# A change to a kernel

A Trainium2 kernel in raw Bass. Each change is traced through the code before it is run; then its result is given, and at the end why.

## The inputs

From the reference program:

~~~python
kernel_name = 'mk_recurrent_d2_jaxref_r8_4ec2f4'
~~~

The reference program's inputs, by name, type and shape:

~~~text
L0_attn_x: float32 [16, 512, 128]
L0_attn_w_att_val: float32 [16, 8, 8]
L0_attn_wv_w: float32 [128, 128]
L0_attn_wv_b: float32 [128]
L0_attn_out_w: float32 [128, 128]
L0_attn_out_b: float32 [128]
L0_ffn_W1: float32 [8, 128, 512]
L0_ffn_W2: float32 [8, 512, 128]
L0_ffn_Wg: float32 [128, 8]
L0_ffn_bg: float32 [8]
L1_attn_wq: float32 [128, 128]
L1_attn_wk: float32 [128, 128]
L1_attn_wv: float32 [128, 128]
L1_attn_wgq: float32 [128, 64]
L1_attn_wgk: float32 [128, 64]
L1_attn_wgv: float32 [128, 64]
L1_attn_r_out_w: float32 [64, 128]
L1_attn_gate_local_w: float32 [16, 8]
L1_attn_gate_remote_w: float32 [16, 8]
L1_attn_w_out: float32 [128, 128]
L1_ffn_wqkv: float32 [2, 128, 1536]
L1_ffn_q_scale: float32 [2, 64]
L1_ffn_k_scale: float32 [2, 64]
L1_ffn_wo: float32 [2, 512, 128]
L1_ffn_ln_g: float32 [2, 128]
L1_ffn_ln_b: float32 [2, 128]
L1_ffn_w1: float32 [2, 128, 682]
L1_ffn_b1: float32 [2, 682]
L1_ffn_w2: float32 [2, 341, 128]
L1_ffn_b2: float32 [2, 128]
~~~

## The kernel

This version passes the check below. Parts that the changes do not touch are left out, as marked.

~~~python
import collections
from contextlib import ExitStack
import numpy as np
import concourse.bass as bass
from concourse import mybir
ALU = mybir.AluOpType
ACT = mybir.ActivationFunctionType
AX = mybir.AxisListType
F32 = mybir.dt.float32
BF16 = mybir.dt.bfloat16
I32 = mybir.dt.int32
P = 128
B, T, E = 16, 512, 128
# ... lines 14 to 17 left out
TILES = B * NT
# ... lines 19 to 139 left out
                   12.4, 12.6, 12.7, 12.8, 14, 14.3, 16.4, 16.5, 16.6, 16.8, 17.2, 17.4, 17.6, 17.8, 18, 18.1,
                   19.4, 19.7, 21.8, 21.9, 22, 22.2, 24.8, 25.1, 25.3, 27.2, 27.3, 27.4, 27.6, 30.2, 30.5,
                   30.7, 32.7, 33, 36.1, 41.5, 44.5, 53, 54, 56, 58, 64.5, 66, 66.2, 66.4, 66.6, 66.8, 66.9,
                   67, 71.4, 71.6, 71.8, 72, 72.2, 72.3, 72.4, 76, 76.2, 76.8, 77, 77.2, 77.4, 77.6, 77.7,
                   77.8, 79, 79.3, 81.4, 81.5, 81.6, 81.8, 82.2, 82.4, 82.6, 82.8, 83, 83.1, 84.4, 84.7, 86.8,
                   86.9, 87, 87.2, 89.8, 90.1, 90.3, 92.2, 92.3, 92.4, 92.6, 95.2, 95.5, 95.7, 97.7, 98, 101.1,
                   106.5),
                  (-115.212, -115.106, -114.535, -114.533, -113.713, -113.711, -113.621, -110.1, -109.796,
                   -109.694, -108.323, -107.106, -106.733, -102.61, -95.102, -94.622, -92.641, -88.903,
                   -85.757, -83.513, -82.72, -82.641, -82.485, -79.953, -78.87, -78.868, -77.623, -77.621,
                   -77.619, -77.617, -77.615, -74.819, -74.454, -73.417, -71.98, -68.873, -67.209, -63.736,
                   -62.859, -62.459, -60.451, -56.778, -55.302, -52.717, -51.917, -50.925, -50.923, -47.887,
                   -43.347, -42.229, -40.728, -34.463, -34.367, -32.086, -29.938, -26.971, -18.199, -17.849,
                   -16.623, -10.783, -7.891, -7.121, -6.619, -6.617, -6.049, -4.439, 0.568, 0.723, 0.725,
                   0.727, 1.015, 3.177, 7.556, 7.558, 7.697, 7.699, 7.701, 7.703, 8.159, 8.161, 8.978, 12.278,
                   13.801, 13.803, 13.805, 13.807, 13.809, 13.811, 13.857, 15.052, 15.094, 15.096, 17.223,
                   18.346, 18.632, 19.129, 20.149, 20.977, 27.315, 27.379, 27.381, 28.12, 31.113, 31.129,
                   32.903, 34.323, 34.918, 34.92, 34.922, 49.785, 50.092, 50.094, 52.408, 56.071, 56.379, 56.381)),
            "a": ((15.4, 16.6, 17.8, 19, 20.2, 21.4, 22.6, 23.8, 25, 26.2, 27.4, 28.6, 29.8, 31, 32.2, 33.4,
                   35.4, 35.6, 37.4, 38.6, 39.8, 41, 42.2, 43.4, 44.6, 45.8, 47, 48.2, 49.4, 50.6, 51.8, 53,
                   54.2, 55.4, 57.4, 57.6, 60.4, 61.6, 62.8, 64, 65.2, 66.4, 67.6, 68.8, 70, 71.2, 72.4, 73.6,
                   74.8, 76, 77.2, 78.4, 80.4, 80.6, 84.4, 85.6, 86.8, 88, 89.2, 90.4, 91.6, 92.8, 94, 95.2,
                   96.4, 97.6, 98.8, 100, 101.2, 102.4, 104.6, 108),
                  (-106.894, -106.892, -105.085, -104.422, -102.066, -101.672, -96.054, -95.86, -95.535,
                   -95.533, -95.531, -93.171, -89.496, -88.369, -83.289, -82.561, -79.565, -79.563, -74.738,
                   -74.178, -74.176, -74.174, -69.351, -69.349, -68.038, -66.233, -65.607, -65.605, -62.68,
                   -60.058, -58.365, -58.363, -56.606, -55.68, -52.295, -52.293, -48.274, -48.272, -48.27,
                   -47.493, -47.445, -45.178, -43.083, -42.838, -41.295, -40.811, -40.643, -40.641, -40.412,
                   -37.224, -36.394, -35.954, -33.776, -32.257, -28.331, -28.329, -27.739, -27.737, -27.629,
                   -27.627, -23.938, -23.936, -23.934, -23.756, -23.754, -23.725, -23.385, -22.194, -20.167,
                   -19.981, -17.46, -10.725)),
            "feed": ((6.175, 8.3, 8.55, 9.05, 9.55),
                     (-115.771, -101.743, -101.413, -101.195, -100.063)),
            "finish": ((11.2, 12.2),
                       (-83.744, -82.744))},
        "vector": {
            "gate": ((113, 113.2, 113.4),
                     (-6.844, -6.765, -4.766)),
            "b": ((0, 0.2, 0.5, 1.5, 2.6, 3, 3.2, 3.5, 5.1, 5.2, 5.3, 5.35, 7.1, 7.2, 7.3, 7.35, 9.1, 9.2, 9.3,
                   9.35, 9.95, 11.1, 11.2, 11.3, 11.35, 11.95, 13.1, 13.2, 13.3, 13.35, 13.95, 14.7, 15.1,
                   15.2, 15.3, 15.35, 15.95, 17.95, 19.95, 22, 22.5),
                  (-4.61, -2.692, -1.18, 6.034, 6.234, 7.206, 7.978, 12.14, 16.498, 20.236, 20.238, 21.707,
                   27.536, 29.874, 29.876, 30.716, 32.015, 36.665, 37.36, 37.532, 37.951, 41.63, 42.706,
                   42.708, 43.486, 43.488, 44.68, 50.376, 50.505, 50.507, 51.355, 51.625, 55.442, 55.695,
                   55.788, 55.79, 59.892, 62.993, 69.282, 69.504, 69.506)),
            "head": ((1, 1.2, 1.5, 6.2, 6.5, 6.6, 6.7, 6.8, 6.9, 16, 16.7, 17.4, 18.1, 18.8, 19.5, 20.2, 20.9,
                      21.6, 22.3, 23, 23.7, 24.4, 25.1, 25.8, 26.5, 28),
                     (2.38, 2.444, 6.902, 14.456, 14.944, 20.206, 21.587, 22.832, 38.114, 51.482, 59.432,
                      59.601, 60.689, 61.087, 61.934, 62.937, 63.513, 64.537, 64.539, 64.701, 64.703, 68.435,
                      68.437, 68.439, 68.441, 69.469)),
            "f": ((4, 4.5, 5, 9.4, 9.9, 10.4, 13.6, 13.9, 14.8, 15.3, 15.8, 19, 19.3, 20.2, 20.5, 20.7, 21.2,
                   24.4, 24.7, 25.6, 25.9, 29.8, 30.1, 31, 31.3, 36.4, 36.7, 43.8, 46, 47, 47.3, 55, 57, 59,
                   62.7, 69, 69.5, 70, 74.4, 74.9, 75.4, 78.6, 78.9, 79.8, 80.3, 80.8, 84, 84.3, 85.2, 85.5,
                   85.7, 86.2, 89.4, 89.7, 90.6, 90.9, 94.8, 95.1, 96, 96.3, 101.4, 101.7, 108.8),
                  (-103.069, -103.067, -102.94, -90.409, -88.457, -85.504, -84.132, -84.13, -78.883, -77.18,
                   -73.096, -69.63, -69.583, -67.173, -64.406, -62.671, -60.659, -59.765, -57.563, -55.291,
                   -52.989, -48.637, -47.142, -37.46, -36.672, -31.21, -29.171, -21.678, -21.339, -16.892,
                   -15.184, -15.182, -13.773, -12.186, -9.15, -2.27, 1.427, 1.429, 6.098, 7.263, 7.852, 12.21,
                   12.333, 13.671, 16.576, 21.377, 24.079, 26.48, 26.482, 27.809, 30.16, 30.785, 31.848, 31.85,
                   38.209, 40.833, 44.235, 44.458, 54.093, 54.095, 57.89, 58.789, 61.584)),
            "a": ((15, 16.2, 17.4, 18.6, 19.8, 21, 22.2, 23.4, 24.6, 25.8, 27, 28.2, 29.4, 30.6, 31.8, 33,
                   34.5, 36, 37, 38.2, 39.4, 40.6, 41.8, 43, 44.2, 45.4, 46.6, 47.8, 49, 50.2, 51.4, 52.6,
                   53.8, 55, 56.5, 58, 60, 61.2, 62.4, 63.6, 64.8, 66, 67.2, 68.4, 69.6, 70.8, 72, 73.2, 74.4,
                   75.6, 76.8, 78, 79.5, 81, 84, 85.2, 86.4, 87.6, 88.8, 90, 91.2, 92.4, 93.6, 94.8, 96, 97.2,
                   98.4, 99.6, 100.8, 102, 103.5, 105, 111),
                  (-107.739, -104.956, -104.737, -104.704, -103.368, -98.446, -97.197, -94.363, -92.301,
                   -92.299, -90.29, -88.753, -87.842, -85.763, -84.908, -84.377, -84.349, -75.791, -74.265,
                   -73.259, -73.257, -71.875, -70.52, -69.615, -68.244, -67.324, -66.881, -64.575, -63.057,
                   -61.725, -61.064, -59.198, -58.148, -57.481, -55.302, -52.792, -51.332, -51.33, -50.112,
                   -50.11, -49.914, -47.778, -46.709, -46.707, -42.817, -41.577, -37.827, -37.825, -37.127,
                   -36.918, -34.254, -33.436, -32.039, -28.999, -23.736, -23.734, -23.732, -23.705, -23.703,
                   -23.701, -23.034, -14.367, -12.764, -12.586, -12.584, -12.582, -12.58, -12.578, -12.576,
                   -12.574, -12.572, -12.57, -8.258)),
            "feed": ((6.55, 6.8, 7.1, 8.8, 9.3, 9.8, 10.725),
                     (-109.397, -107.821, -106.394, -101.193, -98.112, -97.142, -86.418)),
            "finish": ((13.2, 13.4, 13.6),
                       (-83.525, -83.388, -77.015))}}
B_AT = 5
LAYER = 65
LAYER_AT = 1
# ... lines 220 to 225 stand in the diff
TILE = 5.4
AT = {"sums": 3, "root": 4, "scale": 5.5, "turn": 10, "scores": 12, "top": 12.6, "exp": 13, "probs": 15.5, "values": 19, "back": 24.3,
      "wo": 26.2}
HEAD_SCALE = float(D0) ** -0.5
QK_SCALE = 8.0
def shape_constants():
    bf = mybir.dt.np(BF16)
    c = {"ident": np.eye(P, dtype=np.float32), "ident_bf": np.eye(P, dtype=np.float32).astype(bf)}
    c["tri"] = np.triu(np.ones((P, P), np.float32), 1).astype(bf)
    c["block_at"] = np.broadcast_to(np.arange(NBLK, dtype=np.float32) * SLOT, (P, NBLK))
    c["part_off"] = (np.arange(P, dtype=np.float32) - P)[:, None]
    c["ones_bf"] = np.ones((2, 8 * T), np.float32).astype(bf)
    q, k = np.arange(P)[:, None], np.arange(2 * WIN)[None, :]
    band = (k > q % WIN) & (k <= q % WIN + WIN)
    c["win"] = np.where(np.concatenate([band & ((q >= WIN) | (k >= WIN)), band], axis=1), 0.0, MASKED)
    q, k = np.arange(P)[:, None] % FW, np.arange(2 * FW)[None, :]
    band = (k >= q) & (k <= q + FW)
    first, rest = band & ((np.arange(P)[:, None] >= FW) | (k >= FW)), band
    own_first = np.where(np.arange(P)[:, None] < FW, (k + FW) % (2 * FW), k)
    c["band_q"] = np.where(np.concatenate([np.take_along_axis(b, own_first, 1) for b in (first, rest)], axis=1), 0.0, MASKED)
    t = np.arange(T).reshape(NT, P).T[:, :, None]
    lat = np.arange(NL)
    c["lat_q"] = np.where(lat[None, None, :] <= t // POOL, 0.0, MASKED).reshape(P, NT * NL)
    for n in ("win", "band_q", "lat_q"):
        c[n] = c[n].astype(np.float32).astype(bf)
    head = np.arange(P) // D0
    c["picks"] = np.stack([head % 2 == 0, head % 2 == 1, head % 4 < 2, head % 4 >= 2], axis=1).astype(np.float32)
    c["blocks"] = np.kron(np.eye(H0), np.ones((D0, 1))).astype(np.float32)
    half = np.arange(0, FD, 2, dtype=np.float32)
    freq = np.arange(T, dtype=np.float32)[:, None] * (1.0 / 10000.0 ** (half / FD)).astype(np.float32)
    freq = np.concatenate([freq, freq], axis=1)
    base = (half + 0.4 * FD) / (1.4 * FD)
    scale = base[None, :] ** ((np.arange(T) - T // 2) / float(FW // 2))[:, None]
    scale = np.concatenate([scale, scale], axis=1)
    sign = np.where(np.arange(FD) < FD // 2, -1.0, 1.0)
    rot = np.stack([np.cos(freq) * scale * QK_SCALE, np.sin(freq) * scale * sign * QK_SCALE,
                    np.cos(freq) / scale, np.sin(freq) / scale * sign])
    c["rotary"] = rot.reshape(4, NT, P, FD).transpose(2, 0, 1, 3).reshape(P, 4 * T // P * FD).astype(np.float32)
    return {n: np.ascontiguousarray(a) for n, a in c.items()}
def feed_slot(l, after):
    start, pace = FEED_AT[l]
    return start + pace * after
class Banks:
    def __init__(self, tiles, filled, plan):
        self.tiles, self.filled = tiles, filled
        self.number, self.outs = {}, {}
        count = collections.Counter()
        self.plan, self.taken = [product for product, _, _ in plan], 0
        for n, (product, engines, emptied) in enumerate(plan):
            assert product not in self.number, product
            self.number[product] = n
            count.update(emptied[e].num for e in engines)
            self.outs[product] = {e: (emptied[e], count[emptied[e].num]) for e in engines}
    def bank(self, product):
        return self.tiles[self.number[product] % len(self.tiles)]
    def made(self, product):
        return self.filled, self.number[product] + 1
    def brought(self, product, engine):
        return self.outs[product][engine]
    def take(self, pe, product):
        assert product == self.plan[self.taken], (product, self.plan[self.taken])
        self.taken += 1
        n = self.number[product] - len(self.tiles)
        for semaphore, value in self.outs[self.plan[n]].values() if n >= 0 else ():
            pe.wait_ge(semaphore, value)
        return self.bank(product)
    def full(self, eng, product):
        eng.wait_ge(*self.made(product))
        return self.bank(product)
class Stage:
    def __init__(self, banks, stage):
        self.banks, self.stage = banks, stage
    def made(self, product):
        return self.banks.made((self.stage, product))
    def brought(self, product, engine):
        return self.banks.brought((self.stage, product), engine)
    def take(self, pe, product):
        return self.banks.take(pe, (self.stage, product))
    def full(self, eng, product):
        return self.banks.full(eng, (self.stage, product))
# ... lines 306 to 325 left out
def mixer_kernel(nc, x_in, att_w, wv0T, wv0_b, wo0T, wo0_b, W12, Wg, bg, wq, wk, wv, wgq, wgk, wgv,
# ... lines 327 to 329 left out
    with ctx:
# ... lines 331 to 333 left out
        def sem(name):
            sems.append(ctx.enter_context(nc.semaphore(name)))
            return sems[-1]
# ... lines 337 to 347 left out
        wgq_s, wgk_s, wgv_s = (sb(n, [P, NL]) for n in ("wgq_s", "wgk_s", "wgv_s"))
        r_out_s = sb("r_out_s", [NL, E])
        gcol, gateW = sb("gcol", [P, 2]), sb("gateW", [P, 2, H0])
        wqkv_s, wo_s = sb("wqkv_s", [P, DEPTH, 3 * INNER]), sb("wo_s", [P, DEPTH, INNER // P, E])
        w1_s, w2_s = sb("w1_s", [P, DEPTH, 2 * HID]), sb("w2_s", [P, DEPTH, len(HC), E])
        b1_s, b2_s = sb("b1_s", [P, DEPTH, 2, len(HC)]), sb("b2_s", [P, DEPTH, E])
        lng_s, lnb_s = sb("lng_s", [P, DEPTH]), sb("lnb_s", [P, DEPTH])
        qks = sb("qks", [P, DEPTH, 2, FD])
        rotf = sb("rotf", [P, DEPTH, 4, NT, FD])
        x_a, x1_a, xn_a = sb("x_a", [P, NT, E]), sb("x1_a", [P, NT, E]), sb("xn_a", [P, NT, E])
        stats_a, mv_a, rs_a = sb("stats_a", [P, NT, 6]), sb("mv_a", [P, NT, 2]), sb("rs_a", [P, 2, NT])
        kq_a = sb("kq_a", [P, 2, T])
        RING = 2
        Kst_a, Qst_a = sb("Kst_a", [ROWS, RING, 4, T], BF16), sb("Qst_a", [ROWS, RING, 4, T], BF16)
        V_a = sb("V_a", [P, NT, H0, D0 + 1])
        nmax_a, mparts_a = sb("nmax_a", [P, G, NT, 4]), sb("mparts_a", [P, G, NT, 2, 4])
        mhi_a, mT_a = sb("mhi_a", [P, G, NT, 4], BF16), sb("mT_a", [8, 2, T], BF16)
        PR_A = 8
        prob_a = sb("prob_a", [P, PR_A, T])
        parts_a = prob_a[:, 0:3, :].rearrange("p a t -> p (a t)").bitcast(BF16).rearrange("p (w c t) -> p w c t", w=2, t=T)
        og_a, rden_a = sb("og_a", [P, T]), sb("rden_a", [P, NT, 4])
        otok_a, oT_a, s_a = xn_a, sb("oT_a", [P, T]), sb("s_a", [P, T])
        y_a, th_a = sb("y_a", [P, T]), oT_a
        pos, pos_row = sb("pos", [P, TILES], I32), sb("pos_row", [P, NT], I32)
        minus_half = sb("minus_half", [P, 2 * FH])
        stats_b, mv_b, rs_b = sb("stats_b", [P, NT, 6]), sb("mv_b", [P, NT, 2]), sb("rs_b", [P, 2, NT])
        pool_b, xnT_b = sb("pool_b", [P, NL]), sb("xnT_b", [P, WIN + T])
        kT_b, spare_b = sb("kT_b", [P, 2, WIN + T]), sb("spare_b", [P, LH * NL])
        gk_b = spare_b[0:NL].rearrange("p (h l) -> p h l", l=NL)
        V_b, V_l = sb("V_b", [P, WBLOCKS, H0 // 2, 2 * (D0 + 1)]), sb("V_l", [P, LH // 2, 2 * (D0 + 1)])
        max_b, rden_b = sb("max_b", [P, 2, 8]), sb("rden_b", [P, 2, 16])
        loc_b, mix_b = y_a[:].rearrange("p (t e) -> p t e", e=E), s_a
        qT_b, gq_b = prob_a[:, 3:5, :], prob_a[0:NL, 5, :]
        prob_b, probT_b = [prob_a[:, 6, :], prob_a[:, 7, :], sb("prob_b", [P, T])[:]], [oT_a, og_a]
        remT_b = gq_b
        rem_b, gate_b = sb("rem_b", [P, NT, NL]), sb("gate_b", [P, NT, 2, H0])
        hT, xn_n, s_n = sb("hT", [P, T]), sb("xn_n", [P, NT, E]), sb("s_n", [P, T])
        x_b, xn_b, x_f = sb("x_b", [P, NT, E]), sb("xn_b", [P, NT, E]), sb("x_f", [P, NT, E])
        s_b, mix_f = sb("s_b", [P, T]), sb("mix_f", [P, T])
        stats_f, mv_f, rs_f = sb("stats_f", [P, NT, 6]), sb("mv_f", [P, NT, 2]), sb("rs_f", [P, 2, NT])
        xnT_f, hT_f = sb("xnT_f", [P, T]), sb("hT_f", [P, T])
        turn_f = sb("turn_f", [P, 4, T])
        kT = sb("kT", [P, PAIRS, FW + T])
        V_f, V_s = sb("V_f", [P, NT, FH, FD + 1]), sb("V_s", [P, NT, FH, FD + 1])
        ss, rn = sb("ss", [P, 2, 2 * FH]), sb("rn", [P, 2, 2 * FH])
        nmax_f = sb("nmax_f", [P, NT, 2, PAIRS])
        rden_f = sb("rden_f", [P, 2, PAIRS])
        AREA = 8 * INNER + 4 * T
        area, used = sb("area", [P, AREA]), [0]
        def take_area(words):
            used[0] += words
            assert used[0] <= AREA, used
            return area[:, used[0] - words:used[0]]
        qk_raw, sq = (take_area(4 * INNER).rearrange("p (b a n) -> p b a n", b=2, a=2) for _ in range(2))
        turned = turn_f[:].rearrange("p r t -> p (r t)").rearrange("p (a c n) -> p a c n", a=2, c=2)
        qT = take_area(2 * T).rearrange("p (b c q) -> p b c q", b=2, q=P)
        prob_f = [take_area(T), take_area(T), *(sb(f"prob_f{i}", [P, T])[:] for i in range(2))]
        used[0] = 0
        gelu_f, u_f = take_area(T), take_area(len(HC) * T).rearrange("p (c t) -> p c t", t=T)
        otok_f = sb("otok_f", [P, 2, PAIRS, P])
        gelu_l, u_l = (gelu_f, prob_b[2]), (tuple(u_f[:, c, :] for c in range(len(HC))), (kq_a[:, 0, :], kq_a[:, 1, :], s_a[:]))
        def scratch(name, shape):
            return nc.dram_tensor(name, shape, BF16, kind="Internal").ap()
        xs_d = nc.dram_tensor("xs_d", [SLOTS, E], F32, kind="Internal").ap()
        ys_d = nc.dram_tensor("ys_d", [SLOTS, E], F32, kind="Internal").ap()
        dq_a, dk_a = scratch("dq_a", [H0, 2 * SPLIT - 1, D0, T]), scratch("dk_a", [H0, SPLIT, D0, T])
        acc_a, acc_b = banks[3], banks[7]
        def transposes(dst, src, n=E, inc=None):
            for t in range(NT):
                last = nc.tensor.transpose(dst[0:n, t * P:(t + 1) * P], src[:, t, :], ident[:])
            last.then_inc(inc, 1)
        def chain(eng, s):
            count = [0]
            def link(ins):
                count[0] += 1
                ins.then_inc(s, 1)
                eng.wait_ge(s, count[0])
            return link
        s_weights, s_setup, s_zeroed = sem("weights"), sem("setup"), sem("zeroed")
        m_att, m_attW = sem("m_att"), sem("m_attW")
        m_early, m_filled, m_x = sem("m_early"), sem("m_filled"), [sem(f"m_x{c}") for c in range(4)]
        m_var, m_rstd, m_xn, m_dve = sem("m_var"), sem("m_rstd"), sem("m_xn"), sem("m_dve")
        m_tposed, m_tout, m_logits = sem("m_tposed"), sem("m_tout"), sem("m_logits")
        m_hot, m_ranks, m_pos, m_sorted = sem("m_hot"), sem("m_ranks"), sem("m_pos"), sem("m_sorted")
        m_w, m_xs, m_ys = ([sem(f"{n}{i}") for i in range(k)] for n, k in (("m_w", 3), ("m_xs", 4), ("m_ys", 2)))
        m_slotT, m_slotT_out, m_hid, m_gelu, m_y, m_y_out = (
            sem(n) for n in ("m_slotT", "m_slotT_out", "m_hid", "m_gelu", "m_y", "m_y_out"))
        rotary = area[:, 0:4 * NT * FD].rearrange("p (a t d) -> p a t d", a=4, d=FD)
        turned_x = [hT_f[:], hT[:]]
        tri, part_off = sb("tri", [P, P], BF16), sb("part_off", [P, 1])
        block_at, ones_sq = sb("block_at", [P, NBLK]), sb("ones_sq", [P, P], BF16)
        m_stats = spare_b[:, 0:192].rearrange("p (c t s) -> p c t s", c=2, s=6)
        spare_r = rem_b[:].rearrange("p t l -> p (t l)")
        m_mv = spare_r[:, 0:64].rearrange("p (c t s) -> p c t s", c=2, s=2)
        m_rs = spare_r[:, 64:128].rearrange("p (c s t) -> p c s t", c=2, s=2)
        m_half, m_max, m_posf = sb("m_half", [P, 16]), spare_r[:, 128:192], spare_r[:, 192:256]
        m_count, m_count_i = sb("m_count", [P, NX]), sb("m_count_i", [P, NX], I32)
        m_base, m_blocks, m_offs = sb("m_base", [P, NX]), sb("m_blocks", [P, NBLK]), sb("m_offs", [P, NBLK], I32)
        m_cmp = spare_b[:, 192:192 + NBLK * NX].rearrange("p (j e) -> p j e", e=NX)
        half_tiles = TILES // 2
        quarter = TILES // 4
        x_part = [tile[:, 0:quarter * E].rearrange("p (n f) -> p n f", f=E) for tile in
                  (V_s[:].rearrange("p t h c -> p (t h c)"), kT[:].rearrange("p c t -> p (c t)"),
                   area[:, 0:quarter * E], area[:, quarter * E:2 * quarter * E])]
        area_at = half_tiles * E
        w_spare = V_f[:].rearrange("p t h c -> p (t h c)")
        w_ring = [area[:, area_at:area_at + 2 * HX], w_spare[:, 0:2 * HX], w_spare[:, 2 * HX:4 * HX]]
        area_at += 2 * HX
        XS = 4
        slot_ring = area[:, area_at:area_at + XS * SLOT].rearrange("p (r c f) -> p r c f", r=XS, f=E)
        hid_ring = turn_f[:].rearrange("p r t -> p (r t)").rearrange("p (r c s) -> p r c s", r=2, s=SLOT)
        spare = otok_f[:].rearrange("p c t d -> p (c t d)")
        slotT_ring = spare[:, 0:2 * SLOT].rearrange("p (r s) -> p r s", r=2)
        y_ring = spare[:, 2 * SLOT:4 * SLOT].rearrange("p (r c f) -> p r c f", r=2, f=E)
        def by_expert(tile):
            return tile.rearrange("p (n e) -> p n e", e=NX)
        flat_tiles = "p t e -> p (t e)"
        logit, first_e = by_expert(x_b[:].rearrange(flat_tiles)), by_expert(xn_b[:].rearrange(flat_tiles))
        before_e, hot = by_expert(x_f[:].rearrange(flat_tiles)), by_expert(xnT_f[:])
        hot_bf = by_expert(mix_f[:, 0:T // 2].bitcast(BF16))
        scan = [by_expert(s_b[:]), by_expert(s_n[:])]
        place = by_expert(xn_n[:].rearrange(flat_tiles))
        def x_tile(n):
            return x_part[n // quarter][:, n % quarter]
        def block_slot(j):
            return BLOCKS_AT + BLOCK_PACE * j
        def open_sync(sp):
            yield 0
            for dst, src in ((ident[:], consts["ident"]), (Wg_s[:], Wg), (bg_s[:], bg.partition_broadcast(P)),
                             (tri[:], consts["tri"]), (block_at[:], consts["block_at"]), (part_off[:], consts["part_off"]),
                             (ones_sq[:], consts["ones_bf"][0:1, 0:P].rearrange("o n -> (o n)").partition_broadcast(P))):
                sp.dma_start(dst, src).then_inc(m_early, 16)
            for c in range(4):
                if c == 1:
                    yield 1
                sp.dma_start(x_part[c], x_in[4 * c:4 * c + 4].rearrange("b (t p) f -> p (b t) f", p=P)).then_inc(m_x[c], 16)
                if c == 0:
                    for dst, src in ((att_c[:], att_w.rearrange("h d e -> (h d) e")), (blocks[:], consts["blocks"]),
                                     (wv0_s[:], wv0T), (bv0[:], wv0_b.partition_broadcast(P)), (wo0_s[:], wo0T),
                                     (bo0[:], wo0_b.partition_broadcast(P)),
                                     (Kst_a[STACK:ROWS, :, :, :].rearrange("p r h t -> p (r h t)"), consts["ones_bf"])):
                        sp.dma_start(dst, src).then_inc(m_att, 16)
            yield 5
            sp.wait_ge(s_zeroed, 1)
            zeros, rows = turn_f[:].rearrange("p r t -> p (r t)"), xs_d.rearrange("(p r) f -> p (r f)", p=P)
            fills = range(0, SLOTS * E // P, 4 * T)
            for at in fills:
                n = min(4 * T, SLOTS * E // P - at)
                sp.dma_start(rows[:, at:at + n], zeros[:, 0:n]).then_inc(m_filled, 16)
            loads = [(ident_bf[:], consts["ident_bf"]),
                     (win[:], consts["win"].rearrange("p (w k) -> p w k", k=KEYS)), (picks[:], consts["picks"]),
                     (band_q[:], consts["band_q"].rearrange("p (w k) -> p w k", k=P)),
                     (lat_q[:], consts["lat_q"].rearrange("p (t l) -> p t l", l=NL)),
                     (wq_s[:], wq), (wk_s[:], wk), (wv_s[:], wv), (w_out_s[:], w_out),
                     (wgq_s[:], wgq), (wgk_s[:], wgk), (wgv_s[:], wgv), (r_out_s[:], r_out),
                     (gcol[:, 0:1], gate_l.rearrange("h (d o) -> (h d) o", o=1)),
                     (gcol[:, 1:2], gate_r.rearrange("h (d o) -> (h d) o", o=1)),
                     (wqkv_s[:], wqkv.rearrange("l d n -> d l n")),
                     (wo_s[:], wo.rearrange("l (c p) d -> p l c d", p=P)),
                     (w1_s[:], w1.rearrange("l d n -> d l n"))]
            for l in range(DEPTH):
                loads += [(dst[:, l:l + 1], src[l, :].rearrange("(d o) -> d o", o=1)) for dst, src in ((lng_s, ln_g), (lnb_s, ln_b))]
                loads += [(b2_s[:, l, :], b2[l, :].partition_broadcast(P)),
                          (qks[:, l, 0, :], q_sc[l, :].partition_broadcast(P)),
                          (qks[:, l, 1, :], k_sc[l, :].partition_broadcast(P))]
                for c, (c0, n) in enumerate(HC):
                    loads += [(w2_s[0:n, l, c, :], w2[l, c0:c0 + n, :])]
                    loads += [(b1_s[0:n, l, half, c:c + 1],
                               b1[l, half * HID + c0:half * HID + c0 + n].rearrange("(p o) -> p o", o=1))
                              for half in range(2)]
            for dst, src in loads:
                sp.dma_start(dst, src).then_inc(s_weights, 16)
            yield 150
            sp.wait_ge(s_weights, 16 * len(loads))
            def slot_rows(dram, j):
                return dram[j * SLOT:(j + 1) * SLOT, :].rearrange("(c p) f -> p c f", p=P)
            yield 152
            sp.wait_ge(m_sorted, 16 * TILES)
            sp.dma_start(rotary, consts["rotary"].rearrange("p (a t d) -> p a t d", a=4, d=FD)).then_inc(s_weights, 16)
            for j in range(-XS, NBLK):
                if j >= 0:
                    yield block_slot(j) + 9
                if j == 2:
                    sp.wait_ge(s_weights, 16 * len(loads) + 16)
                    sp.sem_inc(s_setup, 1)
                if j >= 0:
                    sp.wait_ge(m_y_out, j + 1)
                    sp.dma_start(slot_rows(ys_d, j), y_ring[:, j % 2]).then_inc(m_ys[j % 2], 16)
                if j + XS < NBLK:
                    sp.dma_start(slot_ring[:, (j + XS) % XS], slot_rows(xs_d, j + XS)).then_inc(m_xs[j % XS], 16)
            yield block_slot(NBLK) + 9
            for i in range(2):
                sp.wait_ge(m_ys[i], 16 * len(range(i, NBLK, 2)))
        def open_gpsimd(pool):
            for c in range(4):
                yield 15 + 7 * c
                pool.wait_ge(m_var, c + 1)
                nc.gpsimd.tensor_tensor(m_rs[:, c % 2, 1, :], m_rs[:, c % 2, 0, :], m_half[:], ALU.pow).then_inc(m_rstd, 1)
            yield 82
# ... lines 547 to 552 stand in the diff
            for j in range(NBLK):
                yield block_slot(j) - 3
                if j == 0:
                    pool.wait_ge(m_pos, 2)
                if j >= 3:
                    pool.wait_ge(m_y, j - 2)
                nc.gpsimd.indirect_dma_start(
                    out=w_ring[j % 3], out_offset=None, in_=W12,
                    in_offset=bass.IndirectOffsetOnAxis(ap=m_offs[:, j:j + 1], axis=0)).then_inc(m_w[j % 3], 16)
            yield block_slot(NBLK) + 9
            for i in range(3):
                pool.wait_ge(m_w[i], 16 * len(range(i, NBLK, 3)))
            pool.dma_reset(range(m_sorted.num, m_sorted.num + 1))
            for i in range(3):
                pool.dma_reset(range(m_w[i].num, m_w[i].num + 1))
        def open_tensor(pe):
            def row_logits(r):
                pe.wait_ge(m_tout, r + 1)
                for t in range(NT):
                    n = NT * r + t
                    last = nc.tensor.matmul(banks[6][:, n * NX:(n + 1) * NX], turned_x[r % 2][:, t * P:(t + 1) * P], Wg_s[:],
                                            start=True, stop=True)
                last.then_inc(m_logits, 1)
            for r in range(B):
                yield 21 + 2.5 * r
                if r == 0:
                    pe.wait_ge(m_early, 16 * 7)
                pe.wait_ge(m_xn, r + 1)
                if r >= 2:
                    pe.wait_ge(m_tout, r - 1)
                for t in range(NT):
                    last = nc.tensor.transpose(banks[4 + r % 2][:, t * P:(t + 1) * P], x_tile(NT * r + t), ident[:])
                last.then_inc(m_tposed, 1)
                if r:
                    row_logits(r - 1)
            row_logits(B - 1)
            yield 67.5
            pe.wait_ge(m_hot, 1)
            pe.wait_ge(m_tout, B)
            hots = hot_bf.rearrange("p n e -> p (n e)")
            nc.tensor.matmul(banks[4][:], tri[:], hots, start=True, stop=True)
            nc.tensor.matmul(banks[5][:], ones_sq[:], hots, start=True, stop=True).then_inc(m_ranks, 1)
            def slots_T(j):
                pe.wait_ge(m_xs[j % XS], 16 * (j // XS + 1))
                if j:
                    pe.wait_ge(m_slotT_out, j)
                for c in range(ST):
                    last = nc.tensor.transpose(banks[4][:, c * P:(c + 1) * P], slot_ring[:, j % XS, c], ident[:])
                last.then_inc(m_slotT, 1)
            def hidden(j):
                pe.wait_ge(m_slotT_out, j + 1)
                pe.wait_ge(m_w[j % 3], 16 * (j // 3 + 1))
                for c in range(XC):
                    if j and c % 2 == 0:
                        pe.wait_ge(m_gelu, 2 * (j - 1) + c // 2 + 1)
                    ps = banks[5 + c // 2]
                    last = nc.tensor.matmul(ps[:, (c % 2) * SLOT:(c % 2 + 1) * SLOT], w_ring[j % 3][:, c * P:(c + 1) * P],
                                            slotT_ring[:, j % 2], start=True, stop=True)
                    if c % 2:
                        last.then_inc(m_hid, 1)
            def outputs(j):
                pe.wait_ge(m_gelu, 2 * (j + 1))
                if j:
                    pe.wait_ge(m_y_out, j)
                ps = banks[7]
                for t in range(ST):
                    for c in range(XC):
                        last = nc.tensor.matmul(ps[:, t * E:(t + 1) * E], hid_ring[:, j % 2, c, t * P:(t + 1) * P],
                                                w_ring[j % 3][:, HX + c * E:HX + (c + 1) * E], start=(c == 0), stop=(c == XC - 1))
                last.then_inc(m_y, 1)
            yield block_slot(0) - 1
            pe.wait_ge(m_pos, 1)
            slots_T(0)
            for j in range(NBLK + 1):
                yield block_slot(j)
                if j < NBLK:
                    hidden(j)
                yield block_slot(j) + 1.5
                if j + 1 < NBLK:
                    slots_T(j + 1)
                yield block_slot(j) + 2
                if j:
                    outputs(j - 1)
        def open_scalar(act):
            for r in range(B):
                yield 22 + 2.5 * r
                act.wait_ge(m_tposed, r + 1)
                if r >= 2:
                    act.wait_ge(m_logits, r - 1)
                nc.scalar.activation(turned_x[r % 2], banks[4 + r % 2][:], ACT.Copy).then_inc(m_tout, 1)
            for j in range(NBLK):
                for c2 in range(XC // 2):
                    yield block_slot(j) + 1 + c2
                    act.wait_ge(m_hid, 2 * j + c2 + 1)
                    if j >= 2 and c2 == 0:
                        act.wait_ge(m_y, j - 1)
                    nc.scalar.activation(hid_ring[:, j % 2, 2 * c2:2 * c2 + 2, :].rearrange("p c s -> p (c s)"),
                                         banks[5 + c2][:], ACT.Gelu_apprx_tanh).then_inc(m_gelu, 1)
        def open_vector(dve):
# ... lines 652 to 667 left out
            def statistics(c):
                dve.wait_ge(m_x[c], 16)
                for i in range(16):
                    last = nc.vector.bn_stats(m_stats[:, c % 2, i, :], x_tile(16 * c + i))
# ... lines 672 to 676 left out
            def normalise(c):
                dve.wait_ge(m_rstd, c + 1)
                for i in range(16):
                    x = x_tile(16 * c + i)
# ... lines 681 to 700 left out
            link(nc.vector.tensor_tensor(logit, by_expert(banks[6][:]), bg_s[:].unsqueeze(1).to_broadcast([P, TILES, NX]), ALU.add))
            link(nc.vector.tensor_reduce(out=m_max, in_=logit, op=ALU.max, axis=AX.X))
            link(nc.vector.tensor_tensor(first_e, logit, m_max.unsqueeze(2).to_broadcast([P, TILES, NX]), ALU.is_equal))
# ... lines 704 to 708 left out
            nc.vector.tensor_copy(hot_bf, hot).then_inc(m_hot, 1)
            yield 68
            dve.wait_ge(m_ranks, 1)
            link(nc.vector.tensor_copy(scan[0], by_expert(banks[5][:])))
            step, now = 1, 0
            while step < TILES:
                nc.vector.tensor_copy(scan[1 - now][:, 0:step], scan[now][:, 0:step])
                link(nc.vector.tensor_tensor(scan[1 - now][:, step:], scan[now][:, step:], scan[now][:, 0:TILES - step], ALU.add))
                step, now = 2 * step, 1 - now
            counts = scan[now][:, TILES - 1, :]
# ... lines 719 to 728 left out
            link(nc.vector.tensor_tensor(scan[1 - now], by_expert(banks[5][:]), m_base[:].unsqueeze(1).to_broadcast([P, TILES, NX]),
# ... lines 730 to 733 left out
            nc.vector.tensor_copy(pos[:], m_posf).then_inc(m_pos, 1)
# ... lines 735 to 738 left out
            nc.vector.tensor_copy(m_offs[:], m_blocks[:]).then_inc(m_pos, 1)
# ... lines 740 to 778 left out
        def engine_sems(p):
            return {e: sem(f"{p}_emptied_by_{e}") for e in ("act", "dve")}
        a_x_in, a_xn, a_split, a_spill = (sem(n) for n in ("a_x_in", "a_xn", "a_split", "a_spill"))
        a_stack = [sem(f"a_stack{g}") for g in range(G)]
        a_mparts, a_mrow = sem("a_mparts"), [sem(f"a_mrow{g}") for g in range(G)]
        a_av, a_og, a_tanh, a_x1 = (sem(n) for n in ("a_av", "a_og", "a_tanh", "a_x1"))
        a_pos, a_y = sem("a_pos"), sem("a_y")
        a_filled, a_emptied = sem("a_filled"), engine_sems("a")
        h_emptied, h_mparts = engine_sems("h"), sem("h_mparts")
        a_dve_step = sem("a_dve_step")
        b_xn, b_pool, b_turned, b_prob, b_av, b_out, b_gate, b_mix = (
            sem(n) for n in ("b_xn", "b_pool", "b_turned", "b_prob", "b_av", "b_out", "b_gate", "b_mix"))
        f_xn_kept, f_x_kept, f_s_kept = sem("f_xn_kept"), sem("f_x_kept"), sem("f_s_kept")
        b_emptied = engine_sems("b")
        f_filled, f_emptied, y_emptied = sem("f_filled"), engine_sems("f"), engine_sems("y")
        f_dve_step = sem("f_dve_step")
        f_var, f_rstd = ([sem(f"{n}{l}") for l in range(DEPTH)] for n in ("f_var", "f_rstd"))
        a_var, a_rstd, b_var, b_rstd = sem("a_var"), sem("a_rstd"), sem("b_var"), sem("b_rstd")
        f_sq, f_root, f_turned, f_summed, f_rot = (sem(n) for n in ("f_sq", "f_root", "f_turned", "f_summed", "f_rot"))
        f_wo, f_mid = sem("f_wo"), sem("f_mid")
        f_x, f_w2, f_bias = ([sem(f"{n}{l}") for l in range(DEPTH)] for n in ("f_x", "f_w2", "f_bias"))
        f_tanh, f_out, f_stored = sem("f_tanh"), sem("f_out"), sem("f_stored")
# ... lines 801 to 878 left out
        def max_to_stack(sp, mT, Qst, landed):
            sp.dma_start(Qst[STACK:ROWS, :, :], mT).then_inc(landed, 16)
        PER = {}
        for per, group in ((1, (a_split, a_xn, a_var, a_rstd, h_mparts, a_pos, a_tanh, a_x1, b_xn, b_pool, b_mix, b_gate, b_var, b_rstd,
# ... lines 883 to 887 left out
            PER |= {s.num: per for s in group}
        def nth(r, s, n):
            return s, PER[s.num] * r + n
# ... lines 891 to 994 left out
        def gate_gpsimd(r, pool, row):
# ... lines 996 to 1002 left out
            for t in range(NT):
                nc.gpsimd.indirect_dma_start(
                    out=y_a[:, t * E:(t + 1) * E], out_offset=None, in_=ys_d,
                    in_offset=bass.IndirectOffsetOnAxis(ap=pos_row[:, t:t + 1], axis=0)).then_inc(a_y, 16)
# ... lines 1007 to 1684 left out
        lo, hi = min(s.num for s in sems), max(s.num for s in sems)
# ... lines 1686 to 1810 left out
~~~

## The check

Each version is built for the chip and then run in the instruction-level simulator with its race detector on. The run must end, and the outputs must be finite and agree with the reference within bounds. A version can fail by a data race, a semaphore race, a deadlock, NaN or inf, wrong values, a read of memory that it has not written, or a refusal by the build. The simulator fills memory that was never written with NaN and refuses most reads of bytes that still belong to an earlier tile. The race detector takes semaphore waits and drains, with what follows from them, as order. Queue order serves between TensorE's matmuls and transposes, except in the row-tile case below; on another engine it does not order a compute instruction's write after an earlier compute instruction's read, whatever the distance. It also counts as data races, when nothing orders them, two engines on one PSUM bank and 32-partition quadrant, reads included; two matmuls from different row tiles of one tiling mode into one bank and quadrant; and two Pool instructions in which different Q7 cores both read or both write the same 16 partitions, the cores being counted from each operand's start partition. A wait on an engine's compute instruction covers its earlier compute instructions. Most reads of SBUF or PSUM bytes last written under another tensor's name are refused, padding included.

## Change 1, to the kernel above

~~~diff
--- before.py
+++ after.py
@@ -220,6 +220,7 @@
 FEED_AT = ((43, 1), (5.8, 0.25))
 FINISH = 11.2
 OPEN_TIMES = ((0, 1000), (0, 1000))
+UNLANDED = 8
 BLOCKS_AT, BLOCK_PACE = 168, 4.9
 H0_TIMES = ((0, 1, 6, 9.5, 12, 15.9, 16, 30), (0.5, 14.2, 44, 52, 56, 70, 82.5, 99))
 A0_TIMES = ((14, 15, 106, 113), (99, 100, 200, 205))
@@ -547,6 +548,8 @@
             pool.wait_ge(m_filled, 16 * len(range(0, SLOTS * E // P, 4 * T)))
             pool.wait_ge(m_pos, 1)
             for n in range(TILES):
+                if n >= UNLANDED:
+                    pool.wait_ge(m_sorted, 16 * (n - UNLANDED + 1))
                 nc.gpsimd.indirect_dma_start(
                     out=xs_d, out_offset=bass.IndirectOffsetOnAxis(ap=pos[:, n:n + 1], axis=0),
                     in_=x_tile(n), in_offset=None).then_inc(m_sorted, 16)
~~~

### Trace

1. Hunk one adds the Python constant `UNLANDED = 8` and touches no buffer. Hunk two, in `open_gpsimd`, puts `pool.wait_ge(m_sorted, 16 * (n - UNLANDED + 1))` before the row scatter of tile n when n >= 8. It touches the semaphore `m_sorted` only. No shape, bank, index or operand changes.

2. The loop by hand. T = 512 and P = 128 give four tiles per row (the `NT` line is left out, but `m_half` is [P, 16] for four rows and `range(16)` agrees), so TILES = 16 * 4 = 64. Trips n = 0..7 issue eight scatters with no wait, each `.then_inc(m_sorted, 16)`. Trip 8 waits for 16 * (8 - 8 + 1) = 16, trip 9 for 32, trip 32 for 400, and trip 63 for 16 * 56 = 896. The total after all scatters is 1024.

3. Can a wait never be met? Before trip n, exactly n scatters have been issued, worth 16n, and the wait asks for 16(n - 7). At n = 8 that is 16 out of 128 in flight; at n = 63 it is 896 out of 1008. Every wait is covered by DMAs issued earlier on the same queue, whose own conditions `m_filled` and `m_pos` come before the loop. `open_sync` waits for `m_sorted` at 16 * TILES = 1024, still reached at trip 63. No cycle arises here.

4. Does the wait change who may touch the data? The scatter reads `x_tile(n)` and `pos[:, n:n + 1]` and writes `xs_d`. The wait on `m_pos` at 1 is still ahead of the loop, and the zero fill is still covered by the `m_filled` wait. Extra waits on Pool remove no order, so no access loses its cover, and no new name is read.

5. What does `m_sorted >= 16` at trip 8 establish? Eight scatters are in flight on one semaphore: numbers 0 to 7, with no wait between them. The Trainium skill's DMA page says that the 16 engines finish independently, each posting its own +1, and that a later DMA's early engine completions can fill the count of an earlier one. So 16 may come from scatter 0, from scatter 5, or from a mix. The name of the formula suggests that scatter n - 8 has landed, yet nothing in the code forces that.

6. Does Pool queue order rescue it? The same page says that DMAs through one engine and queue are not ordered in their writes, and that nothing orders DMAs across the 16 engines. Issue order of the scatters therefore fixes neither which increment arrives first nor which one meets 16. At trip 9 the candidates are scatters 0 to 8 for a value of 32; at trip 63 they are 0 to 62 less whatever earlier waits can pin, and those waits pin none, because each is ambiguous too.

7. How do the other partial DMA waits in the kernel compare? `m_early` is waited on at 16 * 7, with seven increments, so the whole set is needed. `s_weights` is waited on at 16 * len(loads), again everything issued by then; the later rotary load is issued only after that wait. `m_x[c]` has one semaphore per quarter. `m_w[j % 3]` is one per ring slot: the load of block j waits `m_y` at j - 2, which comes after `hidden(j - 3)` waited for the previous load on that semaphore. `m_xs` is split over XS = 4 slots in the same way. Those waits need every increment issued so far on their semaphore. The new one asks for one of eight.

8. Is the wait harmless because no data depends on it? The scatter at trip n reuses nothing that scatter n - 8 held, so the values stay right whichever DMA meets the count. The check, however, counts a wait that different increments can meet as a semaphore fault in itself, independent of data. That condition holds already at trip 8.

9. The final 1024 wait in `open_sync` needs all 64 increments, so `xs_d` is complete before the slot loads, and the `dma_reset` of `m_sorted` stays at the same place, after the block waits. Its ordering with the Pool waits is program order on Pool itself.

10. Weighing: values, bounds, build and termination show no fault. The one fault is the intermediate count on `m_sorted` with eight scatters outstanding, first met at trip 8. The forecast is a semaphore race report; the remaining doubt is whether the detector treats scatters of one Pool queue as finishing in order.

Verdict before the run: it fails with a semaphore race (chance of passing: 27 in 100).

### Result

The version failed with a semaphore race.

~~~text
SemaphoreRace: Pool (I-331) waits for semaphore $121 m_sorted >= 16, which can be met by Pool (I-307) (incremented it to 16) and also by Pool (I-328) (incremented it to 128): on hardware the wait may pass after either.
~~~

## Trying a fix

Step 5 found this fault. In the message, Pool I-331 is trip 8's wait for `m_sorted >= 16`; I-307 is scatter 0 (count 16) and I-328 scatter 7 (count 128). A repair must wait for everything issued; full batches need no new semaphores.

~~~diff
--- before.py
+++ after.py
@@ -549,6 +549,6 @@
             pool.wait_ge(m_pos, 1)
             for n in range(TILES):
-                if n >= UNLANDED:
-                    pool.wait_ge(m_sorted, 16 * (n - UNLANDED + 1))
+                if n and n % UNLANDED == 0:
+                    pool.wait_ge(m_sorted, 16 * n)
                 nc.gpsimd.indirect_dma_start(
                     out=xs_d, out_offset=bass.IndirectOffsetOnAxis(ap=pos[:, n:n + 1], axis=0),
~~~

Trips 8, 16, up to 56 wait for 128, 256, up to 896, which is every increment issued by then. Later scatters are issued behind the wait, so none can stand in for an earlier one, and at most eight stay unlanded. The final count remains 1024 and no semaphore is added. No wait can starve. The remaining risk is an interaction in left-out lines, which looks small because the version without these waits passed. Chance of passing: 95 in 100.

The patched version passed the check.

The run shows that waits for 128, 256, up to 896 pass the check; that at most eight scatters stay unlanded follows from the code. It was not run on a chip. The patch cures the ambiguity but adds more order than the limit needs: trip 8 now waits for scatters 0 to 7, which gives up the sliding overlap. "A repair must wait for everything issued" is too strong: one semaphore per in-flight slot would do as well, with the `1024` wait and `dma_reset` adapted.

## Why change 1 failed

The rule is in the message and on the Trainium skill's DMA page: DMAs in flight that share a semaphore can fill one another's count, so an intermediate value does not say which has landed. Before the change the scatters shared it too, but the only printed wait was for `16 * TILES`, which needs all 64.

On a chip the early wait could pass after another scatter, but no printed access relies on it and Sync still waits for 1024, so the data would likely stay right (not run).

The trace in hindsight. Step 5 decided it, and steps 6 and 8 carried it to the fault that the message reports, at the same trip and value. The result settles the doubt left in step 10 for this wait: the detector does not take the increments on `m_sorted` by scatters of one Pool queue, with no wait between them, as landing in order. The patched version bears out the test used in step 7, that a wait is sound when it needs every increment issued so far, with later ones issued behind the wait. Step 2 took four tiles per row with the `NT` line left out; the fault does not depend on it.

To carry over. When a wait is added to limit how many DMAs are in flight, check that every increment on that semaphore which its value does not count is ordered after the wait or after the increments that it counts. A value that needs every increment issued so far, with later ones issued behind the wait, meets this; an intermediate count over several outstanding DMAs names none of them, even on one queue.
